# A change to a kernel

A Trainium2 kernel in raw Bass. Each change is traced through the code before it is run; then its result is given, and at the end why.

## The inputs

From the reference program:

~~~python
kernel_name = 'mk_adj_resnorm_d1_adj_r2_e5d22d'
_drawn_inputs = setup_inputs
def setup_inputs(seed: int=0):
    np.random.seed(seed)
    _w = jnp.asarray
    def _rec_inputs():
        import jax
        import jax.numpy as jnp
        _gk = jax.random.key(seed)
        x = 0.0002141 + 1 * jax.random.normal(jax.random.fold_in(_gk, 1), (128, 64, 384), jnp.float32)
        _a = jax.random.bernoulli(jax.random.fold_in(_gk, 2), 0.125, (128, 64, 64))
        _a = jnp.logical_or(_a, jnp.swapaxes(_a, -1, -2))
        _a = jnp.logical_or(_a, jnp.eye(64, dtype=bool))
        adj = _a.astype(jnp.int32)
        return (x, adj)
    x, adj = _rec_inputs()
    def _L0_gnn_setup():
        import jax, jax.numpy as jnp
        import numpy as np
        B, S, HID, DEP, DS, NTYPES = (8, 128, 384, 64, 384, 45)
        NEG = -1000000000.0
        key = jax.random.key(seed)
        ks = jax.random.split(key, 10)
        sc = lambda fan_in: 1.0 / np.sqrt(fan_in)
        return {'h': jax.random.normal(ks[0], (B, S, HID), dtype=jnp.float32), 'dep_type_matrix': jax.random.randint(ks[1], (B, S, S), 0, NTYPES), 'dep_emb_table': jax.random.normal(ks[2], (NTYPES, DEP), dtype=jnp.float32), 'W1_w': jax.random.normal(ks[3], (HID + DEP, DS), dtype=jnp.float32) * sc(HID + DEP), 'W1_b': jnp.zeros((DS,), dtype=jnp.float32), 'W2_w': jax.random.normal(ks[4], (HID + DEP, DS), dtype=jnp.float32) * sc(HID + DEP), 'W2_b': jnp.zeros((DS,), dtype=jnp.float32), 'gcn_w': jax.random.normal(ks[5], (HID, HID), dtype=jnp.float32) * sc(HID), 'gcn_b': jnp.zeros((HID,), dtype=jnp.float32), 'Wo_w': jax.random.normal(ks[6], (DS, HID), dtype=jnp.float32) * sc(DS), 'Wo_b': jnp.zeros((HID,), dtype=jnp.float32)}
    _L0_gnn_all = _L0_gnn_setup()
    _L0_gnn_in = {k: v for k, v in _L0_gnn_all.items() if k in ('dep_emb_table', 'W1_w', 'W1_b', 'W2_w', 'W2_b', 'gcn_w', 'gcn_b', 'Wo_w', 'Wo_b')}
    del _L0_gnn_all
    return {'x': x, 'adj': adj, 'L0_gnn_dep_emb_table': _L0_gnn_in['dep_emb_table'], 'L0_gnn_W1_w': _L0_gnn_in['W1_w'], 'L0_gnn_W1_b': _L0_gnn_in['W1_b'], 'L0_gnn_W2_w': _L0_gnn_in['W2_w'], 'L0_gnn_W2_b': _L0_gnn_in['W2_b'], 'L0_gnn_gcn_w': _L0_gnn_in['gcn_w'], 'L0_gnn_gcn_b': _L0_gnn_in['gcn_b'], 'L0_gnn_Wo_w': _L0_gnn_in['Wo_w'], 'L0_gnn_Wo_b': _L0_gnn_in['Wo_b']}
def setup_inputs(seed=0):
    import zlib
    import numpy as np
    out = dict(_drawn_inputs(seed))
    spreads = {'L0_gnn_W1_b': (0.0, 0.1),
     'L0_gnn_W2_b': (0.0, 0.1),
     'L0_gnn_gcn_b': (0.0, 0.1),
     'L0_gnn_Wo_b': (0.0, 0.1)}
    factors = {}
    for name, (base, spread) in spreads.items():
        noise = np.random.default_rng([zlib.crc32(name.encode()), seed]).standard_normal(out[name].shape)
        drawn = base * np.exp(spread * noise) if base else spread * noise
        out[name] = jnp.asarray(drawn.astype(out[name].dtype))
    for name, factor in factors.items():
        out[name] = (out[name] * factor).astype(out[name].dtype)
    return out
~~~

## The kernel

This version passes the check below. Parts that the changes do not touch are left out, as marked.

~~~python
from contextlib import ExitStack
import concourse.bass as bass
from concourse import mybir
F32 = mybir.dt.float32
F32R = mybir.dt.float32r
I32 = mybir.dt.int32
ALU = mybir.AluOpType
ACT = mybir.ActivationFunctionType
AX_X = mybir.AxisListType.X
AX_XY = mybir.AxisListType.XY
# ... lines 11 to 16 stand in the diff
    EDIM, NTYPES = edge.shape[0], edge.shape[1] - 2 * HID
    C = HID // P
    PAIRS = 4
    GT = PAIRS * P
    GROUPS = TOKENS // GT
    HALVES = PAIRS // 2
    HW = HID + 2
    assert 2 * NODES == P and GROUPS % 2 == 0 and GROUPS >= 4
    x_rows = x.rearrange("b n d -> (b n) d").rearrange("(g q p) d -> g p q d", q=PAIRS, p=P)
    out_rows = out.rearrange("b n d -> (b n) d").rearrange("(g q p) d -> g p q d", q=PAIRS, p=P)
    xt_cols = x_t.rearrange("(c p) (g t) -> g p c t", p=P, t=GT)
# ... lines 28 to 33 left out
    with ExitStack() as ctx:
        def sb(name, shape, dt=F32):
            return ctx.enter_context(nc.sbuf_tensor(name, shape, dt))
        def sem(name):
            return ctx.enter_context(nc.semaphore(name))
        ident = sb("ident", [P, P])
        w1t_sb = sb("w1t_sb", [P, C, HID])
        w2t_sb = sb("w2t_sb", [P, C, HID + 1])
        edge_sb = sb("edge_sb", [EDIM, NTYPES + 2 * HID])
        emb_sb = edge_sb[:, 0:NTYPES]
        w1e_sb = edge_sb[:, NTYPES:NTYPES + HID]
        w2e_sb = edge_sb[:, NTYPES + HID:NTYPES + 2 * HID]
        bias_sb = sb("bias_sb", [P, 3 * C])
        b1_sb, b2_sb, gb_sb = (bias_sb[:, n * C:(n + 1) * C] for n in range(3))
        wob_sb = sb("wob_sb", [P, HID])
        gcn_sb = sb("gcn_sb", [P, C, HID])
        wo_sb = sb("wo_sb", [P, C, HID])
        c1_sb = sb("c1_sb", [P, C])
        r_sb = sb("r_sb", [P, C])
        k_sb = sb("k_sb", [P, 1])
        m_hi = sb("m_hi", [P, C, HID], F32R)
        m_lo = sb("m_lo", [P, C, HID], F32R)
        gcn_hi = sb("gcn_hi", [P, C, HW], F32R)
        gcn_lo = sb("gcn_lo", [P, C, HW], F32R)
        wo_hi = sb("wo_hi", [P, C, HID], F32R)
        wo_lo = sb("wo_lo", [P, C, HID], F32R)
        xt_sb = sb("xt_sb", [P, 2, C, GT])
        xt_hi = sb("xt_hi", [P, 2, C, GT], F32R)
        xt_lo = sb("xt_lo", [P, 2, C, GT], F32R)
        x_sb = sb("x_sb", [P, 2, PAIRS, HID])
        adj_sb = sb("adj_sb", [P, 2, PAIRS, NODES], I32)
        neg_sb = sb("neg_sb", [P, 2, PAIRS, NODES])
        gt_sb = sb("gt_sb", [P, C, GT])
        hg_sb = sb("hg_sb", [P, 2, PAIRS, HID + 1])
# ... lines 68 to 73 left out
        attn = sb("attn", [P, PAIRS, P])
        at_sb = sb("at_sb", [P, GT])
        hs_sb = sb("hs_sb", [P, C, GT])
        hs_hi = sb("hs_hi", [P, C, GT], F32R)
        hs_lo = sb("hs_lo", [P, C, GT], F32R)
        y_sb = sb("y_sb", [P, 2, PAIRS, HID])
# ... lines 80 to 85 left out
        adj_max = sb("adj_max", [P, PAIRS, NODES], I32)
        row_max = sb("row_max", [P, 1])
# ... lines 88 to 102 left out
        edges = sb("edges", [P, NODES])
        bank = [ctx.enter_context(nc.psum_tensor(f"bank{i}", [P, 512], F32)) for i in range(8)]
        PROJ_BANK = bank[0:3]
        VALUE_BANK = [bank[0], bank[1], bank[3], bank[2]]
        OUT_BANK = bank[3:7]
# ... lines 108 to 119 stand in the diff
        stored = [sem(f"stored{i}") for i in range(2)]
        max_zero = sem("max_zero")
        adjmax = sem("adjmax")
        rowmax_ready = sem("rowmax_ready")
        rowmax_mm = sem("rowmax_mm")
        allmax_ready = sem("allmax_ready")
        general_ready = sem("general_ready")
# ... lines 127 to 134 stand in the diff
        rk_mm = sem("rk_mm")
        rk_ready = sem("rk_ready")
        gcn_hi_ready = sem("gcn_hi_ready")
        gcn_lo_ready = sem("gcn_lo_ready")
        wo_hi_ready = sem("wo_hi_ready")
        wo_lo_ready = sem("wo_lo_ready")
        xhi = sem("xhi")
        xlo = sem("xlo")
        negm = sem("negm")
        xb = sem("xb")
        proj_mm = sem("proj_mm")
        gt_ready = sem("gt_ready")
        score_mm = sem("score_mm")
        value_mm = sem("value_mm")
        hg_ready = sem("hg_ready")
# ... lines 150 to 156 left out
        hsr = sem("hsr")
        hshi = sem("hshi")
        hslo = sem("hslo")
        hslo1 = sem("hslo1")
        out_mm = sem("out_mm")
        added = sem("added")
        statd = sem("statd")
        aggrd = sem("aggrd")
        veps_ready = sem("veps_ready")
        rstd_ready = sem("rstd_ready")
        y_ready = sem("y_ready")
# ... lines 168 to 199 left out
        def f32(ap):
            return ap.bitcast(F32)
        def run(eng, body):
            body(0, 0, True, False)
            with eng.Fori(0, (GROUPS - 2) // 2) as i:
                body(2 * i + 1, 1, False, False)
                body(2 * i + 2, 0, False, False)
# ... lines 207 to 212 stand in the diff
            for slot in range(2):
                sp.sem_inc(stored[slot], 1)
            sp.dma_start(edge_sb[:], edge).then_inc(edge_loaded, 16)
# ... lines 216 to 223 stand in the diff
            sp.dma_start(wo_sb[:], wo_w.rearrange("(c p) n -> p c n", p=P)).then_inc(wo_loaded, 16)
            sp.dma_start(adj_sb[:, 1], adj_rows[1]).then_inc(adj_loaded[1], 16)
            sp.dma_start(x_sb[:, 0], x_rows[0]).then_inc(x_loaded[0], 16)
            def store(g, slot, h):
                qs = slice(2 * h, 2 * h + 2)
                sp.wait_ge(y_ready, HALVES * g + h + 1)
                sp.dma_start(out_rows[g][:, qs], y_sb[:, slot, qs]).then_inc(stored[slot], 16)
            sp.dma_start(x_sb[:, 1], x_rows[1]).then_inc(x_loaded[1], 16)
            with sp.Fori(0, (GROUPS - 2) // 2) as i:
                for par in (1, 0):
                    g = 2 * i + 2 - par
                    sp.wait_ge(score_mm, g)
                    sp.wait_ge(xlo, g)
                    sp.dma_start(xt_sb[:, 1 - par], xt_cols[g + 1]).then_inc(xt_loaded[1 - par], 16)
                    sp.wait_ge(masked, 3 * g)
                    sp.wait_ge(adjmax, g)
                    sp.dma_start(adj_sb[:, 1 - par], adj_rows[g + 1]).then_inc(adj_loaded[1 - par], 16)
                    sp.wait_ge(added, PAIRS * g)
# ... lines 242 to 253 stand in the diff
                    sp.wait_ge(pair_stored, 1 + 16 * n)
                    sp.dma_start(xt_sb[:, 0, :, 0:P], xt_pair[n]).then_inc(pair_xt_loaded, 16)
                    sp.dma_start(x_sb[:, 0, 0, :], x_pair[n]).then_inc(pair_x_loaded, 16)
                    sp.dma_start(adj_sb[:, 0, 0, :], adj_pair[n]).then_inc(pair_adj_loaded, 16)
                    sp.dma_start(adj_sb[:, 1, 0, :], adjt_pair[n]).then_inc(pair_adj_loaded, 16)
                    sp.wait_ge(pair_y_ready, n + 1)
                    sp.dma_start(out_pair[n], y_sb[:, 0, 0, :]).then_inc(pair_stored, 16)
                sp.wait_ge(pair_stored, 1 + 16 * (TOKENS // P))
        @block.tensor
        def _(pe):
            def three(acc, a_hi, a_lo, b_hi, b_lo, first, last):
# ... lines 265 to 274 stand in the diff
                                   xt_hi[:, par, c, :], xt_lo[:, par, c, :], c == 0, c == C - 1)
                    mm.then_inc(proj_mm, 1)
            def score_stage(g, par):
                pe.wait_ge(gt_ready, C * (g + 1))
                if not (isinstance(g, int) and g == 0):
                    pe.wait_ge(at_ready, g)
                for q in range(PAIRS):
                    for c in range(C):
                        for h in range(2):
                            ts = slice(q * P + h * NODES, q * P + (h + 1) * NODES)
                            mm = pe.matmul(score[h * NODES:(h + 1) * NODES, ts], gt_sb[:, c, ts],
# ... lines 286 to 297 stand in the diff
                               gcn_hi[:, c, :], gcn_lo[:, c, :], c == 0, c == C - 1)
                mm.then_inc(value_mm, 1)
            def turn(g):
                pe.wait_ge(normed, 2 * (g + 1))
                for q in range(PAIRS):
                    mm = pe.transpose(score[:, q * P:(q + 1) * P], attn[:, q, :], ident[:])
                mm.then_inc(turn_mm, 1)
            def mix(g, par):
                pe.wait_ge(at_ready, g + 1)
                pe.wait_ge(hg_ready, PAIRS * (g + 1))
                for f in range(C):
                    if not (isinstance(g, int) and g == 0):
                        pe.wait_ge(added, PAIRS * (g - 1) + f + 2)
                    for q in range(PAIRS):
                        ts = slice(q * P, (q + 1) * P)
# ... lines 313 to 339 stand in the diff
                    mm = pe.matmul(M_BANK[d][:, 0:HID + 1], w1t_sb[:, c, d * P:(d + 1) * P], w2t_sb[:, c, :],
# ... lines 341 to 346 stand in the diff
                              start=(c == 0), stop=(c == C - 1))
            for c in range(C):
                mm = pe.matmul(score[:, C:C + 1], c1_sb[:, c:c + 1].to_broadcast([P, P]),
                               w2t_sb[:, c, HID:HID + 1], start=(c == 0), stop=(c == C - 1))
            mm.then_inc(rk_mm, 1)
            pe.wait_ge(gcn_lo_ready, 1 + C)
# ... lines 353 to 386 stand in the diff
                                       start=True, stop=True)
                mm.then_inc(c_all_mm, 1)
                pe.wait_ge(c_all_ready, 1)
                pe.wait_ge(c12_ready, 1)
                for n, (w, c_all) in enumerate(((w1t_sb, c2_all), (w2t_sb, c1_all))):
                    for f in range(C):
                        for c in range(C):
                            pe.matmul(bank[2 + n][:, f * NTYPES:(f + 1) * NTYPES], w[:, c, f * P:(f + 1) * P],
                                      c_all[:, c, :], start=(c == 0), stop=(c == C - 1))
                for c in range(C):
                    mm = pe.matmul(bank[4][:, 0:NTYPES], ones[:].to_broadcast([P, P]), c12_all[:, c, :],
                                   start=(c == 0), stop=(c == C - 1))
                mm.then_inc(tables_mm, 1)
                pe.wait_ge(tables_ready, 1)
                with pe.Fori(0, TOKENS // P) as n:
                    pe.wait_ge(pair_xt_loaded, 16 * (n + 1))
                    for f in range(C):
                        for c in range(C):
                            for part in (m_hi, m_lo):
                                pe.matmul(bank[0][:, f * P:(f + 1) * P], f32(part[:, c, f * P:(f + 1) * P]),
                                          xt_sb[:, 0, c, 0:P], start=(c == 0 and part is m_hi),
                                          stop=(c == C - 1 and part is m_lo))
                    for acc, table in ((bank[1][:, 0:HID], gcn_sb), (bank[2][:, 0:NTYPES], u_all),
                                       (bank[3][:, 0:NTYPES], r_all)):
                        for c in range(C):
                            mm = pe.matmul(acc, xt_sb[:, 0, c, 0:P], table[:, c, :], start=(c == 0), stop=(c == C - 1))
                    mm.then_inc(pair_x_mm, 1)
                    pe.wait_ge(pair_x_ready, n + 1)
                    for c in range(C):
                        pe.matmul(score[:, 0:P], gt_sb[:, c, 0:P], xt_sb[:, 0, c, 0:P], start=(c == 0), stop=False)
                    pe.wait_ge(pair_pick, 6 * n + 3)
                    pe.matmul(score[:, 0:P], pick_r[:], ident[:], start=False, stop=True).then_inc(pair_score_mm, 1)
                    pe.wait_ge(pair_attn, n + 1)
                    pe.transpose(score[:, P:2 * P], attn[:, 0, :], ident[:]).then_inc(pair_turn_mm, 1)
                    pe.wait_ge(pair_at_ready, n + 1)
                    for f in range(C):
                        mm = pe.matmul(bank[4][:, f * P:(f + 1) * P], hg_sb[:, 0, 0, f * P:(f + 1) * P],
                                       at_sb[:, 0:P], start=True, stop=True)
                    mm.then_inc(pair_mix_mm, 1)
                    pe.wait_ge(pair_hs_ready, n + 1)
                    for c in range(C):
                        mm = pe.matmul(bank[5][:, 0:HID], hs_sb[:, c, 0:P], wo_sb[:, c, :],
                                       start=(c == 0), stop=(c == C - 1))
                    mm.then_inc(pair_out_mm, 1)
        @block.scalar
        def _(act):
            act.dma_start(bias_sb[:], biases).then_inc(bias_loaded, 16)
# ... lines 434 to 442 stand in the diff
            for d in range(C):
                act.wait_ge(gcn_lo_ready, d + 2)
                act.copy(m_hi[:, d, :], M_BANK[d][:, 0:HID]).then_inc(m_hi_ready, 1)
            split_x(1, 1)
            act.wait_ge(wo_loaded, 16)
# ... lines 448 to 458 stand in the diff
                for q in range(PAIRS):
                    a = act.activation(prob[:, q, :], rel[:, q, :], ACT.Exp, bias=nmax[:, q:q + 1],
                                       accum_out=psum_row[:, q:q + 1])
                a.then_inc(expd, 1)
                act.wait_ge(turn_mm, g + 1)
                act.copy(at_sb[:], score[:, 0:GT]).then_inc(at_ready, 1)
                for f in range(C):
# ... lines 466 to 471 stand in the diff
                    act.wait_ge(pair_rel, 5 * (n + 1))
                    act.activation(prob[:, 0, :], rel[:, 0, :], ACT.Exp, bias=nmax[:, 0:1],
                                   accum_out=psum_row[:, 0:1]).then_inc(pair_exp, 1)
                    act.wait_ge(pair_turn_mm, n + 1)
                    act.copy(at_sb[:, 0:P], score[:, P:2 * P]).then_inc(pair_at_ready, 1)
                    act.wait_ge(pair_mix_mm, n + 1)
                    for f in range(C):
                        a = act.activation(hs_sb[:, f, 0:P], bank[4][:, f * P:(f + 1) * P], ACT.Relu,
                                           bias=gb_sb[:, f:f + 1])
                    a.then_inc(pair_hs_ready, 1)
        @block.vector
        def _(dve):
            def value_out(g, slot, q):
                dve.wait_ge(value_mm, PAIRS * g + q + 1)
                dve.tensor_copy(hg_sb[:, slot, q, :], VALUE_BANK[q][:, 0:HID + 1]).then_inc(hg_ready, 1)
            def residual(g, slot, q):
                if q == 0:
                    dve.wait_ge(xb, g + 1)
                    dve.wait_ge(stored[slot], 1 + 16 * HALVES * half(g, slot))
                dve.wait_ge(out_mm, PAIRS * g + q + 1)
                dve.tensor_tensor(y_sb[:, slot, q, :], OUT_BANK[q][:, 0:HID], x_sb[:, slot, q, :],
# ... lines 493 to 514 stand in the diff
            for d in range(C):
# ... lines 516 to 521 stand in the diff
                                  ALU.subtract).then_inc(m_lo_ready, 1)
            dve.wait_ge(rk_mm, 1)
            dve.tensor_copy(k_sb[:], score[:, C:C + 1])
            dve.tensor_copy(r_sb[:], score[:, 0:C]).then_inc(rk_ready, 1)
            for q in range(2):
# ... lines 527 to 535 stand in the diff
                dve.wait_ge(negm, g + 1)
                dve.wait_ge(srow_ready, g + 1)
                if not first:
                    dve.wait_ge(expd, g)
                for q in range(PAIRS):
                    for h in range(2):
                        ps = slice(h * NODES, (h + 1) * NODES)
                        a = dve.scalar_tensor_tensor(
                            rel[ps, q, :], score[ps, q * P + h * NODES:q * P + (h + 1) * NODES],
                            srow[ps, q:q + 1], adj_sb[ps, par, q, :], ALU.add, ALU.mult)
                a.then_inc(masked, 1)
                dve.wait_ge(masked, 3 * g + 1)
                dve.tensor_tensor(rel[:], rel[:], neg_sb[:, par], ALU.add).then_inc(masked, 1)
                dve.wait_ge(masked, 3 * g + 2)
# ... lines 550 to 555 stand in the diff
                if first:
                    dve.wait_ge(attn_zero, 1)
                for h in range(2):
                    ps = slice(h * NODES, (h + 1) * NODES)
                    a = dve.tensor_tensor(attn[ps, :, h * NODES:(h + 1) * NODES], prob[ps],
                                          rsum[ps, :].rearrange("p (q o) -> p q o", o=1)
                                          .to_broadcast([NODES, PAIRS, NODES]), ALU.mult)
                a.then_inc(normed, 1)
                if not first:
# ... lines 565 to 609 stand in the diff
                dve.wait_ge(c_all_mm, 1)
                for n, (c_all, b_sb) in enumerate(((c1_all, b1_sb), (c2_all, b2_sb))):
                    for c in range(C):
                        a = dve.tensor_scalar(c_all[:, c, :], bank[n][:, c * NTYPES:(c + 1) * NTYPES],
                                              b_sb[:, c:c + 1], None, ALU.add)
# ... lines 615 to 618 left out
                for c in range(C):
                    dve.tensor_copy(u_all[:, c, :], bank[2][:, c * NTYPES:(c + 1) * NTYPES])
                    dve.tensor_copy(r_all[:, c, :], bank[3][:, c * NTYPES:(c + 1) * NTYPES])
                dve.tensor_copy(k_all[:], bank[4][:, 0:NTYPES]).then_inc(tables_ready, 1)
# ... lines 623 to 627 left out
                with dve.Fori(0, TOKENS // P) as n:
                    dve.wait_ge(pair_x_mm, n + 1)
                    for c in range(C):
                        dve.tensor_copy(gt_sb[:, c, 0:P], bank[0][:, c * P:(c + 1) * P])
                    dve.tensor_copy(hg_sb[:, 0, 0, 0:HID], bank[1][:, 0:HID])
                    dve.tensor_copy(xr_sb[:], bank[3][:, 0:NTYPES])
                    dve.tensor_tensor(xu_sb[:], bank[2][:, 0:NTYPES], k_all[:], ALU.add).then_inc(pair_x_ready, 1)
                    dve.wait_ge(pair_adj_loaded, 32 * (n + 1))
                    for side, row in ((1, xr_sb), (0, xu_sb)):
                        done = 6 * n + (0 if side else 3)
                        if not side:
                            dve.wait_ge(pair_pick, done)
                        dve.tensor_tensor(onehot[:], adj_sb[:, side, 0, :].rearrange("p (m o) -> p m o", o=1)
# ... lines 641 to 643 left out
                        dve.wait_ge(pair_pick, done + 1)
                        dve.tensor_tensor(onehot[:], onehot[:], spread(row[:]), ALU.mult).then_inc(pair_pick, 1)
                        dve.wait_ge(pair_pick, done + 2)
                        if side:
                            for h in range(2):
                                ps = slice(h * NODES, (h + 1) * NODES)
                                a = dve.tensor_reduce(pick_r[ps, ps], onehot[ps], AX_X, ALU.add)
                        else:
                            a = dve.tensor_reduce(pick_u[:], onehot[:], AX_X, ALU.add)
# ... lines 653 to 655 left out
                    for h in range(2):
                        ps = slice(h * NODES, (h + 1) * NODES)
                        a = dve.tensor_tensor(rel[ps, 0, :], score[ps, ps], pick_u[ps], ALU.add)
                    a.then_inc(pair_rel, 1)
                    dve.tensor_scalar(edges[:], adj_sb[:, 0, 0, :], 0, None, ALU.not_equal).then_inc(pair_rel, 1)
                    dve.wait_ge(pair_rel, 5 * n + 2)
                    dve.tensor_scalar(neg_sb[:, 0, 0, :], edges[:], NEG, -NEG, ALU.mult, ALU.add)
                    dve.tensor_tensor(rel[:, 0, :], rel[:, 0, :], edges[:], ALU.mult).then_inc(pair_rel, 1)
                    dve.wait_ge(pair_rel, 5 * n + 3)
                    dve.tensor_tensor(rel[:, 0, :], rel[:, 0, :], neg_sb[:, 0, 0, :], ALU.add).then_inc(pair_rel, 1)
# ... lines 666 to 670 left out
                    for h in range(2):
                        ps = slice(h * NODES, (h + 1) * NODES)
                        a = dve.tensor_tensor(attn[ps, 0, ps], prob[ps, 0, :],
# ... lines 674 to 677 left out
                    dve.tensor_tensor(y_sb[:, 0, 0, :], bank[5][:, 0:HID], x_sb[:, 0, 0, :],
                                      ALU.add).then_inc(pair_y, 1)
                    dve.wait_ge(pair_y, 3 * n + 1)
                    dve.tensor_tensor(y_sb[:, 0, 0, :], y_sb[:, 0, 0, :], wob_sb[:], ALU.add).then_inc(pair_y, 1)
                    dve.wait_ge(pair_y, 3 * n + 2)
                    dve.bn_stats(stats[:, 0, :], y_sb[:, 0, 0, :]).then_inc(pair_y, 1)
# ... lines 684 to 687 left out
                    dve.tensor_scalar(y_sb[:, 0, 0, :], y_sb[:, 0, 0, :], mv[:, 0, 0:1], rstd[:, 0:1],
                                      ALU.subtract, ALU.mult).then_inc(pair_y_ready, 1)
        @block.gpsimd
        def _(pool):
            def split_x(g, slot):
                pool.wait_ge(xhi, g + 1)
                pool.wait_ge(adj_loaded[slot], 16 * (half(g, slot) + 1))
                if not isinstance(g, int) or g > 1:
                    pool.wait_ge(masked, 3 * (g - 1))
                pool.tensor_tensor(xt_lo[:, slot], xt_sb[:, slot], f32(xt_hi[:, slot]),
                                   ALU.subtract).then_inc(xlo, 1)
            def mask(g, slot):
                pool.tensor_scalar(neg_sb[:, slot], adj_sb[:, slot], NEG, -NEG, ALU.mult, ALU.add).then_inc(negm, 1)
            def bias_x(g, slot):
                pool.wait_ge(x_loaded[slot], 16 * (half(g, slot) + 1))
# ... lines 703 to 711 stand in the diff
                pool.tensor_tensor(rstd[:, qs], veps[:, qs], mhalf[:, qs], ALU.pow).then_inc(rstd_ready, 1)
            pool.memset(mhalf[:], -0.5)
            pool.memset(eps_sb[:], EPS)
            pool.iota(kinds[:], pattern=[[1, NTYPES]], base=0, channel_multiplier=0).then_inc(kinds_ready, 1)
            pool.memset(ident[:], 0.0).then_inc(ident_zero, 1)
# ... lines 717 to 724 stand in the diff
            bias_x(0, 0)
            def body(g, par, first, last):
                if not first and not last:
# ... lines 728 to 744 stand in the diff
                    pool.tensor_tensor(veps[:, 0:1], mv[:, 0, 1:2], eps_sb[:, 0:1], ALU.add).then_inc(pair_veps, 1)
                    pool.wait_ge(pair_veps, n + 1)
                    pool.tensor_tensor(rstd[:, 0:1], veps[:, 0:1], mhalf[:, 0:1], ALU.pow).then_inc(pair_rstd, 1)
def kernel(x, adj, L0_gnn_dep_emb_table, L0_gnn_W1_w, L0_gnn_W1_b, L0_gnn_W2_w, L0_gnn_W2_b,
# ... lines 749 to 780 left out
~~~

## The check

Each version is built for the chip and then run in the instruction-level simulator with its race detector on. The run must end, and the outputs must be finite and agree with the reference within bounds. A version can fail by a data race, a semaphore race, a deadlock, NaN or inf, wrong values, a read of memory that it has not written, or a refusal by the build. The simulator fills memory that was never written with NaN and refuses most reads of bytes that still belong to an earlier tile.

## Change 1, to the kernel above

~~~diff
--- before.py
+++ after.py
@@ -11,6 +11,7 @@
 P = 128
 NEG = 1.0e9
 EPS = 1e-5
+WARM_UP = 2
 def gnn_layernorm_kernel(nc, x, x_t, adj, adj_t, edge, biases, w1_t, w2_t, gcn_w, wo_w, wo_b, out):
     HID, TOKENS = x_t.shape
     NODES = adj.shape[2]
@@ -108,12 +109,14 @@
         MIX_BANK = bank[4:7]
         score = bank[7]
         M_BANK = bank[4:7]
+        C_BANK = bank[2], bank[7]
         edge_loaded = sem("edge_loaded")
         bias_loaded = sem("bias_loaded")
         w12_loaded = [sem(f"w12_loaded{c}") for c in range(C)]
         gcn_loaded = sem("gcn_loaded")
         wob_loaded = sem("wob_loaded")
         wo_loaded = sem("wo_loaded")
+        xt0_loaded = sem("xt0_loaded")
         xt_loaded = [sem(f"xt_loaded{i}") for i in range(2)]
         x_loaded = [sem(f"x_loaded{i}") for i in range(2)]
         adj_loaded = [sem(f"adj_loaded{i}") for i in range(2)]
@@ -127,8 +130,12 @@
         ident_zero = sem("ident_zero")
         ident_ready = sem("ident_ready")
         attn_zero = sem("attn_zero")
-        c_mm = sem("c_mm")
-        c_ready = sem("c_ready")
+        c2_mm = sem("c2_mm")
+        c1_mm = sem("c1_mm")
+        c2_ready = sem("c2_ready")
+        c1_ready = sem("c1_ready")
+        xt0_hi = sem("xt0_hi")
+        xt0_lo = sem("xt0_lo")
         m_mm = sem("m_mm")
         m_hi_ready = sem("m_hi_ready")
         m_lo_ready = sem("m_lo_ready")
@@ -207,6 +214,7 @@
             body(GROUPS - 1, 1, False, True)
         def half(g, slot):
             return g // 2 if isinstance(g, int) else (g - slot) // 2
+        STORES = [HALVES * (GROUPS // 2), HALVES * (GROUPS // 2 - 1) + PAIRS]
         block = ctx.enter_context(nc.Block())
         @block.sync
         def _(sp):
@@ -216,8 +224,9 @@
             for c in range(C):
                 sp.dma_start(w2t_sb[:, c, 0:HID], w2_t[c * P:(c + 1) * P]).then_inc(w12_loaded[c], 16)
                 sp.dma_start(w1t_sb[:, c], w1_t[c * P:(c + 1) * P]).then_inc(w12_loaded[c], 16)
+            sp.dma_start(xt_sb[:, 0, :, 0:GT // 2], xt_cols[0][:, :, 0:GT // 2]).then_inc(xt0_loaded, 16)
             sp.dma_start(gcn_sb[:], gcn_w.rearrange("(c p) n -> p c n", p=P)).then_inc(gcn_loaded, 16)
-            sp.dma_start(xt_sb[:, 0], xt_cols[0]).then_inc(xt_loaded[0], 16)
+            sp.dma_start(xt_sb[:, 0, :, GT // 2:GT], xt_cols[0][:, :, GT // 2:GT]).then_inc(xt_loaded[0], 16)
             sp.dma_start(adj_sb[:, 0], adj_rows[0]).then_inc(adj_loaded[0], 16)
             sp.dma_start(xt_sb[:, 1], xt_cols[1]).then_inc(xt_loaded[1], 16)
             sp.dma_start(wob_sb[:], wo_b.to_broadcast([P, HID])).then_inc(wob_loaded, 16)
@@ -242,12 +251,14 @@
                     sp.dma_start(x_sb[:, 1 - par], x_rows[g + 1]).then_inc(x_loaded[1 - par], 16)
                     for h in range(HALVES):
                         store(g - 1, 1 - par, h)
-            for g in (GROUPS - 2, GROUPS - 1):
-                for h in range(HALVES):
-                    store(g, g % 2, h)
+            for h in range(HALVES):
+                store(GROUPS - 2, 0, h)
+            for q in range(PAIRS):
+                sp.wait_ge(y_ready, HALVES * (GROUPS - 1) + q + 1)
+                sp.dma_start(out_rows[GROUPS - 1][:, q], y_sb[:, 1, q]).then_inc(stored[1], 16)
             again = is_general(sp)
             for slot in range(2):
-                sp.wait_ge(stored[slot], 1 + 16 * HALVES * (GROUPS // 2))
+                sp.wait_ge(stored[slot], 1 + 16 * STORES[slot])
             with sp.If(again):
                 sp.sem_inc(pair_stored, 1)
                 with sp.Fori(0, TOKENS // P) as n:
@@ -265,10 +276,10 @@
                 pe.matmul(acc, a_hi, b_hi, start=first, stop=False)
                 pe.matmul(acc, a_hi, b_lo, start=False, stop=False)
                 return pe.matmul(acc, a_lo, b_hi, start=False, stop=last)
-            def proj(g, par):
+            def proj(g, par, all_values=False):
                 pe.wait_ge(xlo, g + 1)
                 for f in range(C):
-                    pe.wait_ge(hg_ready, PAIRS * g + min(f + 1, 2))
+                    pe.wait_ge(hg_ready, PAIRS * (g + 1) if all_values and f == 2 else PAIRS * g + min(f + 1, 2))
                     fs = slice(f * P, (f + 1) * P)
                     for c in range(C):
                         mm = three(PROJ_BANK[f][:, 0:GT], m_hi[:, c, fs], m_lo[:, c, fs],
@@ -286,12 +297,15 @@
                                            xt_sb[:, par, c, ts], start=(c == 0), stop=(c == C - 1))
                 mm.then_inc(score_mm, 1)
             def value(g, par, q):
-                pe.wait_ge(xlo, g + 1)
+                if isinstance(g, int) and g == 0 and q < 2:
+                    pe.wait_ge(xt0_lo, 1)
+                else:
+                    pe.wait_ge(xlo, g + 1)
                 if q < 2:
                     if not isinstance(g, int) or g > 0:
                         pe.wait_ge(gt_ready, C * (g - 1) + q + 1)
                 elif q == 3:
-                    pe.wait_ge(gt_ready, C * (g + 1))
+                    pe.wait_ge(gt_ready, C if isinstance(g, int) and g == 1 else C * (g + 1))
                 ts = slice(q * P, (q + 1) * P)
                 for c in range(C):
                     mm = three(VALUE_BANK[q][:, 0:HW], xt_hi[:, par, c, ts], xt_lo[:, par, c, ts],
@@ -313,27 +327,35 @@
                         mm = pe.matmul(MIX_BANK[f][:, ts], hg_sb[:, par, q, f * P:(f + 1) * P], at_sb[:, ts],
                                        start=True, stop=True)
                     mm.then_inc(mix_mm, 1)
-            def out_stage(g, q):
-                if q > 0:
-                    pe.wait_ge(hsr, C * g + q)
-                elif not (isinstance(g, int) and g == GROUPS - 1):
-                    pe.wait_ge(hg_ready, PAIRS * (g + 1) + 3)
+            def out_chunk(g, q, c):
+                if c == 0:
+                    if q > 0:
+                        pe.wait_ge(hsr, C * g + q)
+                    elif not (isinstance(g, int) and g == GROUPS - 1):
+                        pe.wait_ge(hg_ready, PAIRS * (g + 1) + 3)
                 ts = slice(q * P, (q + 1) * P)
+                acc = OUT_BANK[q][:, 0:HID]
+                pe.wait_ge(hshi, C * g + c + 1)
+                pe.matmul(acc, hs_hi[:, c, ts], wo_hi[:, c, :], start=(c == 0), stop=False)
+                pe.matmul(acc, hs_hi[:, c, ts], wo_lo[:, c, :], start=False, stop=False)
+                if c == 1:
+                    pe.wait_ge(hslo1, g + 1)
+                else:
+                    pe.wait_ge(hslo, 2 * g + (1 if c == 0 else 2))
+                mm = pe.matmul(acc, hs_lo[:, c, ts], wo_hi[:, c, :], start=False, stop=(c == C - 1))
+                if c == C - 1:
+                    mm.then_inc(out_mm, 1)
+            pe.wait_ge(attn_zero, 1)
+            for _ in range(WARM_UP):
+                pe.matmul(OUT_BANK[0][:, 0:HID], attn[:, 0, :], attn[:, 0:C, :].rearrange("p q n -> p (q n)"),
+                          start=True, stop=True)
+            pe.wait_ge(edge_loaded, 16)
+            for acc, w, done in ((C_BANK[1], w2e_sb, c2_mm), (C_BANK[0], w1e_sb, c1_mm)):
                 for c in range(C):
-                    if c == 1:
-                        pe.wait_ge(hslo1, g + 1)
-                    else:
-                        pe.wait_ge(hslo, 2 * g + (1 if c == 0 else 2))
-                    mm = three(OUT_BANK[q][:, 0:HID], hs_hi[:, c, ts], hs_lo[:, c, ts],
-                               wo_hi[:, c, :], wo_lo[:, c, :], c == 0, c == C - 1)
-                mm.then_inc(out_mm, 1)
-            pe.wait_ge(edge_loaded, 16)
-            for n, w in enumerate((w1e_sb, w2e_sb)):
-                for c in range(C):
-                    mm = pe.matmul(score[:, n * C + c:n * C + c + 1], w[:, c * P:(c + 1) * P], emb_sb[:, 1:2],
+                    mm = pe.matmul(acc[:, c:c + 1], w[:, c * P:(c + 1) * P], emb_sb[:, 1:2],
                                    start=True, stop=True)
-            mm.then_inc(c_mm, 1)
-            pe.wait_ge(c_ready, 2)
+                mm.then_inc(done, 1)
+            pe.wait_ge(c2_ready, 1)
             for c in range(C):
                 pe.wait_ge(w12_loaded[c], 32)
                 for d in range(C):
@@ -341,6 +363,7 @@
                                    start=(c == 0), stop=(c == C - 1))
                     if c == C - 1:
                         mm.then_inc(m_mm, 1)
+            pe.wait_ge(c1_ready, 1)
             for d in range(C):
                 for c in range(C):
                     pe.matmul(score[:, d:d + 1], w2t_sb[:, c, d * P:(d + 1) * P], c1_sb[:, c:c + 1],
@@ -353,34 +376,46 @@
             for q in range(2):
                 value(0, 0, q)
             pe.wait_ge(m_lo_ready, C)
+            proj(0, 0)
+            value(0, 0, 2)
+            value(0, 0, 3)
             def body(g, par, first, last):
-                proj(g, par)
-                value(g, par, 2)
-                value(g, par, 3)
                 score_stage(g, par)
                 if first:
+                    for q in range(3):
+                        value(1, 1, q)
                     pe.wait_ge(ident_ready, 1)
                     pe.wait_ge(wo_lo_ready, 1)
                 else:
                     for q in range(PAIRS):
-                        out_stage(g - 1, q)
-                if not last:
-                    value(g + 1, 1 - par, 0)
+                        for c in range(C):
+                            out_chunk(g - 1, q, c)
+                    if not last:
+                        value(g + 1, 1 - par, 0)
+                turn(g)
                 if first:
-                    value(g + 1, 1 - par, 1)
-                turn(g)
-                if not first and not last:
+                    value(1, 1, 3)
+                elif not last:
                     value(g + 1, 1 - par, 1)
                 mix(g, par)
+                if not last:
+                    proj(g + 1, 1 - par, all_values=first)
+                if not first and not last:
+                    value(g + 1, 1 - par, 2)
+                    value(g + 1, 1 - par, 3)
             run(pe, body)
+            for c in range(C):
+                for q in range(2):
+                    out_chunk(GROUPS - 1, q, c)
+            for q in range(2, PAIRS):
+                for c in range(C):
+                    out_chunk(GROUPS - 1, q, c)
             pe.wait_ge(rowmax_ready, 1)
             pe.wait_ge(at_ready, GROUPS)
             pe.transpose(score[0:1, 0:P], row_max[:], ident[:]).then_inc(rowmax_mm, 1)
-            for q in range(PAIRS):
-                out_stage(GROUPS - 1, q)
             with pe.If(is_general(pe)):
                 for slot in range(2):
-                    pe.wait_ge(stored[slot], 1 + 16 * HALVES * (GROUPS // 2))
+                    pe.wait_ge(stored[slot], 1 + 16 * STORES[slot])
                 for n, w in enumerate((w1e_sb, w2e_sb)):
                     for c in range(C):
                         mm = pe.matmul(bank[n][:, c * NTYPES:(c + 1) * NTYPES], w[:, c * P:(c + 1) * P], emb_sb,
@@ -434,9 +469,17 @@
             def split_x(g, slot):
                 act.wait_ge(xt_loaded[slot], 16 * (half(g, slot) + 1))
                 act.copy(xt_hi[:, slot], xt_sb[:, slot]).then_inc(xhi, 1)
+            def project_out(g):
+                for f in range(C):
+                    act.wait_ge(proj_mm, C * g + f + 1)
+                    act.activation(gt_sb[:, f, :], PROJ_BANK[f][:, 0:GT], ACT.Identity,
+                                   bias=r_sb[:, f:f + 1]).then_inc(gt_ready, 1)
+            act.wait_ge(xt0_loaded, 16)
+            act.copy(xt_hi[:, 0, :, 0:GT // 2], xt_sb[:, 0, :, 0:GT // 2]).then_inc(xt0_hi, 1)
             act.wait_ge(gcn_loaded, 16)
             act.copy(gcn_hi[:, :, 0:HID], gcn_sb[:]).then_inc(gcn_hi_ready, 1)
-            split_x(0, 0)
+            act.wait_ge(xt_loaded[0], 16)
+            act.copy(xt_hi[:, 0, :, GT // 2:GT], xt_sb[:, 0, :, GT // 2:GT]).then_inc(xhi, 1)
             for d in range(C):
                 act.wait_ge(m_mm, d + 1)
                 act.copy(gcn_hi[:, d, HID:HW], M_BANK[d][:, HID:HID + 1].to_broadcast([P, 2])).then_inc(gcn_hi_ready, 1)
@@ -448,11 +491,8 @@
             act.copy(wo_hi[:], wo_sb[:]).then_inc(wo_hi_ready, 1)
             act.wait_ge(rk_ready, 1)
             act.wait_ge(bias_loaded, 16)
+            project_out(0)
             def body(g, par, first, last):
-                for f in range(C):
-                    act.wait_ge(proj_mm, C * g + f + 1)
-                    act.activation(gt_sb[:, f, :], PROJ_BANK[f][:, 0:GT], ACT.Identity,
-                                   bias=r_sb[:, f:f + 1]).then_inc(gt_ready, 1)
                 if not first and not last:
                     split_x(g + 1, 1 - par)
                 act.wait_ge(masked, 3 * (g + 1))
@@ -466,6 +506,8 @@
                     act.wait_ge(mix_mm, C * g + f + 1)
                     act.activation(hs_sb[:, f, :], MIX_BANK[f][:, 0:GT], ACT.Relu,
                                    bias=gb_sb[:, f:f + 1]).then_inc(hsr, 1)
+                if not last:
+                    project_out(g + 1)
             run(act, body)
             with act.If(is_general(act)):
                 with act.Fori(0, TOKENS // P) as n:
@@ -493,22 +535,27 @@
                                   ALU.add).then_inc(added, 1)
                 dve.wait_ge(added, PAIRS * g + q + 1)
                 dve.bn_stats(stats[:, q, :], y_sb[:, slot, q, :]).then_inc(statd, 1)
-            def moments(h):
-                for q in (2 * h, 2 * h + 1):
+            def moments(pairs):
+                for q in pairs:
                     a = dve.bn_aggr(mv[:, q, :], stats[:, q, :])
                 a.then_inc(aggrd, 1)
-            def normalise(g, slot, h):
-                dve.wait_ge(rstd_ready, HALVES * g + h + 1)
-                for q in (2 * h, 2 * h + 1):
+            def normalise(g, slot, n, pairs):
+                dve.wait_ge(rstd_ready, HALVES * g + n)
+                for q in pairs:
                     a = dve.tensor_scalar(y_sb[:, slot, q, :], y_sb[:, slot, q, :], mv[:, q, 0:1], rstd[:, q:q + 1],
                                           ALU.subtract, ALU.mult)
                 a.then_inc(y_ready, 1)
             dve.memset(attn[:], 0.0).then_inc(attn_zero, 1)
             dve.memset(adj_max[:], 0).then_inc(max_zero, 1)
-            dve.wait_ge(c_mm, 1)
             dve.wait_ge(bias_loaded, 16)
-            dve.tensor_tensor(w2t_sb[:, :, HID], score[:, C:2 * C], b2_sb, ALU.add).then_inc(c_ready, 1)
-            dve.tensor_tensor(c1_sb[:], score[:, 0:C], b1_sb, ALU.add).then_inc(c_ready, 1)
+            dve.wait_ge(c2_mm, 1)
+            dve.tensor_tensor(w2t_sb[:, :, HID], C_BANK[1][:, 0:C], b2_sb, ALU.add).then_inc(c2_ready, 1)
+            dve.wait_ge(c1_mm, 1)
+            dve.tensor_tensor(c1_sb[:], C_BANK[0][:, 0:C], b1_sb, ALU.add).then_inc(c1_ready, 1)
+            halves = [slice(0, GT // 2), slice(GT // 2, GT)]
+            dve.wait_ge(xt0_hi, 1)
+            dve.tensor_tensor(xt_lo[:, 0, :, halves[0]], xt_sb[:, 0, :, halves[0]], f32(xt_hi[:, 0, :, halves[0]]),
+                              ALU.subtract).then_inc(xt0_lo, 1)
             dve.wait_ge(gcn_hi_ready, 1)
             dve.tensor_tensor(gcn_lo[:, :, 0:HID], gcn_sb[:], f32(gcn_hi[:, :, 0:HID]),
                               ALU.subtract).then_inc(gcn_lo_ready, 1)
@@ -516,6 +563,9 @@
                 dve.wait_ge(gcn_hi_ready, d + 2)
                 dve.tensor_tensor(gcn_lo[:, d, HID:HW], M_BANK[d][:, HID:HID + 1].to_broadcast([P, 2]),
                                   f32(gcn_hi[:, d, HID:HW]), ALU.subtract).then_inc(gcn_lo_ready, 1)
+            dve.wait_ge(xhi, 1)
+            dve.tensor_tensor(xt_lo[:, 0, :, halves[1]], xt_sb[:, 0, :, halves[1]], f32(xt_hi[:, 0, :, halves[1]]),
+                              ALU.subtract).then_inc(xlo, 1)
             for d in range(C):
                 dve.wait_ge(m_hi_ready, d + 1)
                 dve.tensor_tensor(m_lo[:, d, :], M_BANK[d][:, 0:HID], f32(m_hi[:, d, :]),
@@ -527,9 +577,9 @@
                 value_out(0, 0, q)
             dve.wait_ge(wo_hi_ready, 1)
             dve.tensor_tensor(wo_lo[:], wo_sb[:], f32(wo_hi[:]), ALU.subtract).then_inc(wo_lo_ready, 1)
+            for q in range(2, PAIRS):
+                value_out(0, 0, q)
             def body(g, par, first, last):
-                value_out(g, par, 2)
-                value_out(g, par, 3)
                 dve.wait_ge(hg_ready, PAIRS * (g + 1))
                 dve.tensor_scalar(srow[:], hg_sb[:, par, :, HID], k_sb[:, 0:1], None, ALU.add).then_inc(srow_ready, 1)
                 dve.wait_ge(score_mm, g + 1)
@@ -550,6 +600,11 @@
                 dve.tensor_reduce(nmax[:], rel[:], AX_X, ALU.max, negate=True).then_inc(masked, 1)
                 if not first:
                     residual(g - 1, 1 - par, 0)
+                if first:
+                    dve.wait_ge(max_zero, 1)
+                else:
+                    dve.wait_ge(adjmax, g)
+                dve.tensor_tensor(adj_max[:], adj_max[:], adj_sb[:, par], ALU.max).then_inc(adjmax, 1)
                 dve.wait_ge(expd, g + 1)
                 dve.reciprocal(rsum[:], psum_row[:]).then_inc(normed, 1)
                 dve.wait_ge(normed, 2 * g + 1)
@@ -565,45 +620,48 @@
                     residual(g - 1, 1 - par, 1)
                     dve.wait_ge(statd, PAIRS * (g - 1) + 2)
                     residual(g - 1, 1 - par, 2)
-                    moments(0)
+                    moments((0, 1))
                     residual(g - 1, 1 - par, 3)
                     dve.wait_ge(statd, PAIRS * g)
-                if not last:
+                if first:
+                    for q in range(PAIRS):
+                        value_out(1, 1, q)
+                elif not last:
                     value_out(g + 1, 1 - par, 0)
-                if not first:
-                    moments(1)
-                    normalise(g - 1, 1 - par, 0)
-                if not last:
+                    moments((2, 3))
+                    normalise(g - 1, 1 - par, 1, (0, 1))
                     value_out(g + 1, 1 - par, 1)
-                if not first:
-                    normalise(g - 1, 1 - par, 1)
-                if first:
-                    dve.wait_ge(max_zero, 1)
+                    normalise(g - 1, 1 - par, 2, (2, 3))
                 else:
-                    dve.wait_ge(adjmax, g)
-                dve.tensor_tensor(adj_max[:], adj_max[:], adj_sb[:, par], ALU.max).then_inc(adjmax, 1)
-                if last:
-                    dve.wait_ge(adjmax, GROUPS)
-                    dve.tensor_reduce(row_max[:], adj_max[:], AX_XY, ALU.max).then_inc(rowmax_ready, 1)
+                    moments((2, 3))
                 for f in range(C):
                     dve.wait_ge(hsr, C * g + f + 1)
                     dve.tensor_copy(hs_hi[:, f, :], hs_sb[:, f, :]).then_inc(hshi, 1)
-                    if f == 1:
-                        dve.wait_ge(hshi, C * g + 2)
+                    if (f != 1) if last else (f == 1):
+                        dve.wait_ge(hshi, C * g + f + 1)
                         dve.tensor_tensor(hs_lo[:, f, :], hs_sb[:, f, :], f32(hs_hi[:, f, :]),
-                                          ALU.subtract).then_inc(hslo1, 1)
+                                          ALU.subtract).then_inc(hslo if last else hslo1, 1)
+                if not first and not last:
+                    value_out(g + 1, 1 - par, 2)
+                    value_out(g + 1, 1 - par, 3)
+                if last:
+                    normalise(g - 1, 1 - par, 1, (0, 1))
+                    normalise(g - 1, 1 - par, 2, (2, 3))
+                    dve.wait_ge(adjmax, GROUPS)
+                    dve.tensor_reduce(row_max[:], adj_max[:], AX_XY, ALU.max).then_inc(rowmax_ready, 1)
             run(dve, body)
+            g = GROUPS - 1
+            for q in range(PAIRS):
+                residual(g, 1, q)
+                dve.wait_ge(statd, PAIRS * g + q + 1)
+                moments((q,))
+                if q > 0:
+                    normalise(g, 1, q, (q - 1,))
+            normalise(g, 1, PAIRS, (PAIRS - 1,))
             dve.wait_ge(rowmax_mm, 1)
             dve.tensor_reduce(all_max[:], score[0:1, 0:P], AX_X, ALU.max).then_inc(allmax_ready, 1)
             dve.wait_ge(allmax_ready, 1)
             dve.tensor_scalar(general[:], all_max[:], 1.0, None, ALU.is_gt).then_inc(general_ready, 1)
-            g = GROUPS - 1
-            for h in range(HALVES):
-                residual(g, 1, 2 * h)
-                residual(g, 1, 2 * h + 1)
-                dve.wait_ge(statd, PAIRS * g + 2 * h + 2)
-                moments(h)
-                normalise(g, 1, h)
             with dve.If(is_general(dve)):
                 dve.memset(ones[:], 1.0)
                 dve.memset(pick_r[:], 0.0).then_inc(zero_ready, 1)
@@ -703,9 +761,8 @@
                 pool.tensor_tensor(x_sb[:, slot], x_sb[:, slot],
                                    wob_sb[:].rearrange("p (o n) -> p o n", o=1).to_broadcast([P, PAIRS, HID]),
                                    ALU.add).then_inc(xb, 1)
-            def inverse_std(g, h):
-                qs = slice(2 * h, 2 * h + 2)
-                n = HALVES * g + h + 1
+            def inverse_std(g, part, qs):
+                n = HALVES * g + part + 1
                 pool.wait_ge(aggrd, n)
                 pool.tensor_tensor(veps[:, qs], mv[:, qs, 1], eps_sb[:, qs], ALU.add).then_inc(veps_ready, 1)
                 pool.wait_ge(veps_ready, n)
@@ -717,8 +774,9 @@
             pool.wait_ge(ident_zero, 1)
             pool.affine_select(out=ident[:], in_=ident[:], compare_op=ALU.not_equal, fill=1.0, base=0,
                                pattern=[[-1, P]], channel_multiplier=1).then_inc(ident_ready, 1)
-            split_x(0, 0)
+            pool.wait_ge(adj_loaded[0], 16)
             mask(0, 0)
+            pool.wait_ge(xlo, 1)
             split_x(1, 1)
             mask(1, 1)
             pool.wait_ge(wob_loaded, 16)
@@ -728,17 +786,17 @@
                     split_x(g + 1, 1 - par)
                     mask(g + 1, 1 - par)
                 if not first:
-                    inverse_std(g - 1, 0)
-                    inverse_std(g - 1, 1)
+                    inverse_std(g - 1, 0, slice(0, 2))
+                    inverse_std(g - 1, 1, slice(2, 4))
                 if not last:
                     bias_x(g + 1, 1 - par)
-                for f in (0, 2):
+                for f in ((1,) if last else (0, 2)):
                     pool.wait_ge(hshi, C * g + f + 1)
                     pool.tensor_tensor(hs_lo[:, f, :], hs_sb[:, f, :], f32(hs_hi[:, f, :]),
-                                       ALU.subtract).then_inc(hslo, 1)
+                                       ALU.subtract).then_inc(hslo1 if last else hslo, 1)
             run(pool, body)
-            for h in range(HALVES):
-                inverse_std(GROUPS - 1, h)
+            for q in range(PAIRS):
+                inverse_std(GROUPS - 1, q, slice(q, q + 1))
             with pool.If(is_general(pool)):
                 with pool.Fori(0, TOKENS // P) as n:
                     pool.wait_ge(pair_aggr, n + 1)
~~~

### Trace

1. The hunks in order.
- Constants: `WARM_UP = 2`; `C_BANK = bank[2], bank[7]`; new semaphores `xt0_loaded`, `c2_mm`, `c1_mm`, `c2_ready`, `c1_ready`, `xt0_hi`, `xt0_lo`; `c_mm` and `c_ready` go; `STORES` is new.
- sync: the slot 0 load of group 0 is cut into two halves; the last group is stored per pair.
- tensor: `proj` gains `all_values`; `value` has new waits for g=0 and g=1; `out_stage` becomes `out_chunk`; warm-up matmuls; c1/c2 split; a rotated body; new tail order.
- scalar: `project_out` is rotated, with split copies of group 0.
- vector: `moments` and `normalise` take pair lists; `adj_max` moves; the tail moves.
- gpsimd: `inverse_std` takes a slice; last-group `hs_lo` roles swap; `split_x(0, 0)` goes.

2. Store counts. `y_ready` per group is 2 through group G-2, so 2(G-1) before the last group, which then adds 4. The last group's store waits 2(G-1)+q+1: consistent. `TOKENS` is 8192, `GT` 512, `GROUPS` 16. Slot 0 has 8 groups of 2 stores, 16. Slot 1 has 7 of 2 plus 4, 18; `STORES` = [16, 2*7+4=18]. `residual(15, 1, 0)` waits `1 + 16*2*7` = 225, met by seven earlier slot 1 groups. `rstd_ready` for the last group: `inverse_std(15, q)` gives n = 30+q+1, and `normalise(g, 1, q, (q-1,))` waits 30+q, which is part q-1. The final wait is 34, part 3. `aggrd` matches.

3. Warm-up. `attn[:, 0:C, :]` is [128,3,128] flattened to 384, contiguous, and `attn_zero` covers it. It writes bank 3 with zeros, start and stop set. Is bank 3 next used by PE itself? `VALUE_BANK[2]` is bank[3], PE again with start; PE order keeps that. `OUT_BANK[0]` has no reader before. Closed.

4. C banks. c2 goes to bank 7, columns 0:3, read by DVE after `c2_mm`. c1 goes to bank 2, read after `c1_mm`. While DVE reads bank 7, PE writes bank 2: distinct. After `c2_ready`, PE writes `M_BANK` 4-6. Does anything write bank 2 before `c1_ready`? PE waits `c1_ready` before the r matmuls into `score`, and the values of group 0 and `proj` f=2 come after. `c2_mm` is incremented at 1 after the loop; `a.then_inc` counts are single. `m_mm` needs `w2t_sb[:, c, HID]`, written before `c2_ready`. DVE's read of `c1_sb` has `c1_ready`. The r and k results land in bank 7 columns 0:4 after `c2_ready`: ordered.

5. Group 0 x. ACT copies half 0 after `xt0_loaded`, increments `xt0_hi`; DVE computes lo half 0 → `xt0_lo`. ACT half 1 → `xhi`=1, DVE half 1 → `xlo`=1. Does `xlo` 1 imply half 0? The same DVE wrote both, in order; PE waited `xt0_lo` for `value(0,0,0)` before `proj`, so PE has both. Does `xlo` at 1 come only from DVE? Pool waits `xlo` 1 before `split_x(1, 1)`, so its increment to 2 follows. ACT's `split_x(1, 1)` gives `xhi` 2 and DVE's `wait_ge(xhi, 1)` could be met by the ACT increments in order only: same engine. sync reloads `xt_sb[:, 0]` for group 2 at trip i=0, par=1, g=1: `score_mm` ≥1 and `xlo` ≥1. Reads of `xt_sb` slot 0 half 0 by DVE precede `xlo`, strict FIFO on DVE; PE score reads finish by `score_mm`. ACT's copies precede `xhi`, on which DVE waited. Group 2's `xt_hi` slot 0 write by ACT `split_x(2, 0)` in body(1): what orders it after PE's `value(0, 0, 3)` and `proj(0, 0)` reads? Act waits `xt_loaded[0]` ≥ 32, which follows `score_mm` 1, after both on PE. `half(2,0)`=1, so 32: slot 0 has 16 from half 1 of group 0, then 16. Closed.

6. Pool's removed `split_x(0, 0)` carried `xhi` and `adj_loaded[0]` waits. `mask(0, 0)` now has `adj_loaded[0]` explicitly. `split_x(g)` for g=2 waits `masked` 3, for the `neg_sb` reader. Unchanged.

7. Values and PSUM banks through the first trips. `VALUE_BANK` = 0, 1, 3, 2; `PROJ_BANK` 0, 1, 2. Group 0: `value(0,0,0)` bank 0, q1 bank 1; `value_out` raises `hg_ready` to 2. `proj(0)` f=0 waits 1, f=1 waits 2, f=2 waits 2: banks 0, 1, 2. Then `value(0,0,2)` bank 3, `value(0,0,3)` waits `gt_ready` 3, bank 2. `gt_ready` from `project_out(0)` in the ACT prologue, which waits `proj_mm`. ACT reaches it after `rk_ready`, `bias_loaded` and `wo_hi`; PE issues `rk_mm` earlier. No cycle.
 DVE raises `hg_ready` to 4 after `value_out(0,0,2)` and 3, before the body. It needs `wo_hi_ready` first, independent.

8. Body 0. `score_stage(0)` writes bank 7: the earlier contents, r and k, were read by DVE before `rk_ready`; does PE know? It waits `gt_ready` 3, and ACT waited `rk_ready` before `project_out`. Closed. Then `value(1,1,0..2)`: q0 waits `xlo` 2 and `gt_ready` C*0+1; bank 0 was read by ACT `project_out(0)` f=0. q1 bank 1 waits 2. q2 writes bank 3 with no wait in `value`: the reader of bank 3's group 0 value is DVE `value_out(0,0,2)`, at `hg_ready` 3. Has PE waited for `hg_ready` ≥3 before? `proj(0)` waited at most 2, `value(0,0,3)` waits `gt_ready` 3 only, `score_stage(0)` the same; `wo_lo_ready` comes after the loop of three values, and even precedes `value_out(0,0,2)` on DVE. `mix(0)` waits `hg_ready` 4, but later.

9. Is there a transitive order? `value(1,1,2)` needs `xlo` ≥2, from Pool after `xlo` 1, `xhi` 2: Pool's `split_x(1, 1)` waits `adj_loaded[1]`, no `masked` for g=1. ACT's `xhi` 2 comes in the prologue after `m_hi`. None of these follow DVE's `value_out(0,0,2)`. `gt_ready` 3 comes from ACT after `proj_mm` 3, `rk_ready` 1, `wo_loaded`. DVE passes `rk_ready` before `value_out(0,0,0)`, 1, then `wo_lo`, then `value_out(0,0,2)`. So no edge from the bank 3 read to PE's bank 3 write. `proj(0)` f=2 waiting `hg_ready` 2 does not reach 3. `value(0,0,3)` lies in between on PE, but PE order tells nothing of DVE.

10. Could timing hide it? The sequence on PE between `value(0,0,2)` and `value(1,1,2)` is one value, 24 small score matmuls and two values, several µs, while DVE may still be in the `wo_lo` subtract of 1152 fp32 per partition. A detector that follows ordering edges flags it regardless. The overwrite with `start` in a bank VectorE reads is exactly the PSUM hazard the Trainium skill's PSUM page names: nothing in the chip arbitrates, and the bank must be guarded by a semaphore.
 Does the lines-left-out part hold a wait? The `value` hunk and its tail are printed up to `mm.then_inc(value_mm, 1)`; body 0 is wholly printed. The `score_stage` waits are printed: `gt_ready` C*(g+1), and `at_ready` only for g>0. So no hidden wait on PE.

11. Middle trip comparison, g=2: `value(3,0..)` q2 after `proj(3)` in body(2). `proj(3)` f=1 waits `hg_ready` 4*3+2=14, so value 2 of group 2 (`hg_ready` 11) has been read. Also `out_chunk(g,0)` writes bank 3 with a wait on `hg_ready` 4(g+1)+3. So only the first trip lacks it.

12. Remaining places. `value(1,1,3)` after `turn(0)` waits `gt_ready` C = 3; bank 2's previous content is value (0,0,3), read at `hg_ready` 4. `turn(0)` waits `normed` 2, which DVE raises after `srow`, itself after `value_out(0,0,3)`: ordered. `proj(1, all_values=True)` f=2 waits `hg_ready` 8, so bank 2 is read.

13. `hg_sb` slot 1 group 1 writes are fresh. `residual` reads banks 3-6: bank 3 by `out_chunk(0,0,0)` waits `hg_ready` 7, `value_out(1,1,2)`. MIX banks 4-6 versus out banks: `out_chunk` q>0 waits `hsr` C*g+q. `mix` waits `added`. DVE g=0 runs four `value_out(1,..)` before `hs_hi`; `value(1,1,3)` comes before `mix(0)` on PE, so no cycle. Tail: `out_chunk(15,0..1)` c=0 needs `hslo` 2*15+1, from DVE itself in the last body; earlier `hslo` increments came from Pool, 30, ordered before by `out_mm` and DVE's `residual(14)` waits. Last `hslo1` is Pool's, 16; earlier DVE's. The tail's all-max transpose waits `rowmax_ready` and `at_ready`. Nothing fails sooner.

14. Weighing. The unguarded access is `value(1, 1, 2)` rewriting bank 3 in body 0 against DVE's `value_out(0, 0, 2)` copy: no semaphore chain orders the two. It is met early, in the prologue's wake, before any output check. Other counts agree. The forecast is a data race on PSUM bank 3; the doubt left is whether the detector counts an edge missed here.

Verdict before the run: it fails with a data race (chance of passing: 12 in 100).

### Result

The version failed with a data race.

~~~text
PsumBankConflict: PSUM bank conflict (core 0): PE WRITE(bank3) and the earlier DVE READ(bank3) both use PSUM bank 3, partitions 0-31, and nothing orders them: the earlier instruction is DVE instruction #19 and engine PE is only synchronized with DVE instructions through #17.
Prior Instruction I-1427 : DVE TensorCopy wait:S[value_mm]>=3 out=[dt.float32@hg_sb_set+770:[[3080, 128], [1, 385]]] in=[dt.float32@bank3_set:[[512, 128], [1, 385]]]  update:S[hg_ready]++1
Current Instruction I-391 :  PE Matmult wait:S[xlo]>=2 out=[dt.float32@bank3_set:[[512, 128], [1, 386]]] in=[dt.float32r@gcn_hi_set:[[1158, 128], [1, 386]], dt.float32r@xt_hi_set+1792:[[3072, 128], [1, 128]]] start_tensor_calc=True stop_tensor_calc=False tile_size=(128, 128) tile_position=(0, 0) 
~~~

## Trying a fix

Step 8 found it: I-391 is `value(1, 1, 2)`, whose `xlo` >= 2 wait leaves PE synchronized only through DVE #17, the `hg_ready` 2 copy. I-1427, DVE #19, supplies `hg_ready` 3, so that count must be awaited before bank 3's rewrite.

~~~diff
--- before.py
+++ after.py
@@ -383,6 +383,8 @@
                 score_stage(g, par)
                 if first:
-                    for q in range(3):
+                    for q in range(2):
                         value(1, 1, q)
+                    pe.wait_ge(hg_ready, PAIRS - 1)
+                    value(1, 1, 2)
                     pe.wait_ge(ident_ready, 1)
                     pe.wait_ge(wo_lo_ready, 1)
~~~

The wait for `hg_ready` 3 orders PE's first rewrite of bank 3 after `value_out(0, 0, 2)`. No deadlock follows: that copy needs `value_mm` 3, already issued, and `wo_hi_ready`, which needs nothing later from PE. Bank 2 is covered by `turn(0)` waiting for `normed`, and later trips have `hg_ready`, `gt_ready` and `added` waits. The remaining risk is a second fault in the reordered tail, hidden so far; its printed counts balance. Chance of passing: 88 in 100.

The patched version passed the check.

The passing run confirms that `hg_ready` 3 orders the rewrite of bank 3 and that no second fault hid behind it under the check; the patched version was not run on a chip. The patch cures the fault. It gives up only the freedom of `value(1, 1, 2)` to start before the `value_out(0, 0, 2)` copy ends, the overlap that was the fault. Nothing else of the change goes, and the printed code shows no other place to mend.

## Why change 1 failed

The deciding rule is that a PE write and a DVE read in one PSUM bank and one 32-partition quadrant need an order between them; here both cover all four quadrants. The Trainium skill's PSUM page gives its source: the chip does not arbitrate, and overlapping accesses raise `PSUM_COLLISION` and give wrong data. The copy would be wrong on a chip if DVE lagged far enough for the write to meet or precede it.

Before the change `value(1, 1, 2)` followed `proj(1, 1)`, whose f=1 waits for `hg_ready` 4+2=6.

The trace in hindsight. Steps 8 and 9 decided it, and they hold.

Step 11 is false in one place: "`value(3,0..)` q2". With g=2, par 0, the call `value(g + 1, 1 - par, 2)` is `value(3, 1, 2)`. Its counts hold: `proj(3)` f=1 waits for 14, and group 2's third copy gives 11. Step 4 is false in one place too: "DVE's read of `c1_sb`". DVE writes `c1_sb`, and PE reads it in the r and k matmuls after `pe.wait_ge(c1_ready, 1)`; the order that the step claims holds.

Step 10's "several µs" was a guess on which nothing rested. The doubt in step 14, whether the detector counts an ordering edge that the trace missed, is settled: the message says that nothing orders the two, and the patched version, with that one wait added, passed.

To carry over. When a rotated prologue moves a matmul ahead of the stage whose wait used to cover it, recount for each PSUM bank it rewrites the highest semaphore value the tensor queue has already waited for, against the value the bank's last reader posts. A wait on another semaphore serves as well if its increment is ordered after that read, as the wait for `normed` in `turn(0)` does for bank 2.
